# A change to a kernel

A Trainium2 kernel in raw Bass. Each change is traced through the code before it is run; then its result is given, and at the end why.

## The kernel

This version passes the check below. Parts that the changes do not touch are left out, as marked.

~~~python
from contextlib import ExitStack
import numpy as np
import concourse.bass as bass
from concourse import mybir
dt = mybir.dt
F32, F16, BF16, F8 = dt.float32, dt.float16, dt.bfloat16, dt.float8e4
I32, U16, U8 = dt.int32, dt.uint16, dt.uint8
ALU = mybir.AluOpType
ACT = mybir.ActivationFunctionType
# ... lines 10 to 19 stand in the diff
def build_program(nc, x, src, dst, et, g_w, g_ih, g_hh, g_bih, g_bhh, c_w0, c_b0, c_w1, c_b1,
                  r_w, r_self, m_win, m_bin, m_rw, m_rb, m_ww, m_wb, m_w1, m_b1, m_w2, m_b2,
                  m_cw, m_cb, m_wout, m_bout, out):
    N, D = x.shape
    E = src.shape[0]
    NT = -(-N // P)
    NP = NT * P
    TAIL = N - (NT - 1) * P
    NW = -(-N // WN)
    NG = -(-NW // GW)
    NWP = NG * GW
    NC = NWP * WN
    U = SLOTS * GW
# ... lines 33 to 39 stand in the diff
    EC = E // EP
# ... lines 41 to 47 left out
    done = {k: top.enter_context(nc.semaphore(f"done_{k}")) for k in ("pe", "dve", "act", "pool")}
    count = {k: 0 for k in done}
    def tick(k, inst):
        count[k] += 1
        inst.then_inc(done[k], 1)
        return done[k], count[k]
    seen = {k: {} for k in engines}
    def need(k, *tokens):
        for t in tokens:
            if t is None:
                continue
            if isinstance(t, list):
                need(k, *t)
                continue
            sem, value = t
            if seen[k].get(sem.name, 0) < value:
                engines[k].wait_ge(sem, value)
                seen[k][sem.name] = value
    slots = {}
    def dma(k, name, out_, in_, **kw):
        if name not in slots:
            slots[name] = [top.enter_context(nc.semaphore(f"dma_{name}")), 0]
        s = slots[name]
        engines[k].dma_start(out_, in_, **kw).then_inc(s[0], 16)
        s[1] += 16
        return s[0], s[1]
    def gather(name, out_, table, idx):
# ... lines 75 to 77 left out
        nc.gpsimd.indirect_dma_start(out=out_, out_offset=None, in_=table,
                                     in_offset=bass.IndirectOffsetOnAxis(ap=idx, axis=0)).then_inc(s[0], 16)
        s[1] += 16
        return s[0], s[1]
    def V(inst):
        return tick("dve", inst)
    def S(inst):
        return tick("act", inst)
    def G(inst):
        return tick("pool", inst)
    def T(inst):
        return tick("pe", inst)
    def scope():
        return ExitStack()
    made = []
    def sbuf(ctx, name, shape, dtype):
        made.append(name)
        return ctx.enter_context(nc.sbuf_tensor(f"{name}_{len(made)}", shape, dtype))
    def barrier():
        nc.all_engine_barrier()
    vec, act, pool, pe, sp = nc.vector, nc.scalar, nc.gpsimd, nc.tensor, nc.sync
# ... lines 99 to 101 left out
    pd = nc.dram_tensor("packed_counts", (NP, NP), I32).ap()
    sd = nc.dram_tensor("packed_sym", (NP, NP), I32).ap()
    deg_row = nc.dram_tensor("deg_row", (N,), F32).ap()
# ... lines 105 to 112 left out
    xpark = nc.dram_tensor("x_parked", (P, NT * D), F32).ap()
    bank = [top.enter_context(nc.psum_tensor(f"bank{i}", [P, BANK], F32)) for i in range(8)]
    A = sbuf(top, "counts", [P, NT, NC], F8)
    ident = sbuf(top, "ident", [P, P], F32)
    ones_bf = sbuf(top, "ones_bf", [P, 1], BF16)
# ... lines 118 to 120 left out
    xn = sbuf(top, "x_nodes", [P, NT, D], F32)
    t_ones = V(vec.memset(ones_f[:], 1.0))
    t_onesb = V(vec.memset(ones_bf[:], 1.0))
# ... lines 124 to 129 left out
    t_x = [dma("sp", "x_tail", xn[0:TAIL, NT - 1, :], x[full:N, :])]
    for i0 in range(0, NT - 1, 4):
        t_x.append(dma("sp", f"x_{i0}", xn[:, i0:i0 + 4, :],
                       x[i0 * P:(i0 + 4) * P, :].rearrange("(i p) f -> p i f", p=P)))
    with scope() as c1:
        thr = sbuf(c1, "thr", [P, WB], F32)
        row = sbuf(c1, "row", [P, WB], I32)
        with scope() as c0:
# ... lines 138 to 164 left out
            t_lb = dma("sp", "last_in", lastb[:], bass.AP(last_dram.tensor, 0, [[0, P], [1, NLG]]))
# ... lines 166 to 175 left out
            barrier()
# ... lines 177 to 179 left out
        with scope() as c0:
# ... lines 181 to 186 left out
            def v(inst):
                need("dve", V(inst))
# ... lines 189 to 213 left out
            free = [None] * 8
# ... lines 215 to 232 left out
            barrier()
        HC = 2 * WCOL
        cols = sbuf(c1, "cols", [P, HC, U], BF16)
# ... lines 236 to 250 stand in the diff
        strip_free = [None, None]
        strip_tok = []
        packed_out = []
        for g in range(NG):
            q = g % 2
            sc = [scal[:, i, g].rearrange("p j w -> p (j w)")[:, None, :] for i in range(3)]
# ... lines 257 to 260 left out
            t_oh = V(vec.tensor_tensor(oh_w[q][:], oh_s[q][:], sc[2].to_broadcast([P, P, U]), ALU.mult))
            need("pe", t_oh)
# ... lines 263 to 269 stand in the diff
            for w in range(GW):
                ab = AB[w // 4]
# ... lines 272 to 278 stand in the diff
                ho = bank[hk][:, (w % 2) * HC:(w % 2 + 1) * HC]
                for j in range(SLOTS):
# ... lines 281 to 285 left out
                    t_h = pe.matmul(ho, oh_w[q][:, :, u], oh_c[q][:, :, u], start=(j == 0), stop=(j == SLOTS - 1))
# ... lines 287 to 295 left out
                if w % 4 == 3:
                    need("act", t_pa)
# ... lines 298 to 330 stand in the diff
        return ap[0:full, :].rearrange("(i p) f -> p i f", p=P), ap[full:N, :]
    bank_free = [None] * 8
    scale_tmp = {}
    fast = True
    def feature_pair(ctx, name, width=D):
# ... lines 336 to 341 stand in the diff
    def now(k):
        return done[k], count[k]
    def v(inst):
        t_ = V(inst)
        need("dve", t_)
        return t_
# ... lines 348 to 352 left out
        return P if i < NT - 1 else TAIL
# ... lines 354 to 390 stand in the diff
            need("act", T(tt))
# ... lines 392 to 398 stand in the diff
        c, cw = ch
        need("pe", bank_free[bk])
        for i in range(NT):
# ... lines 402 to 408 stand in the diff
                              start=(i == 0 and part == 0), stop=(i == NT - 1 and part == 1))
        return T(m)
# ... lines 411 to 419 left out
    def add_to_x(bk, ch, tok):
        r_, i0, n_ = chunk_rows(ch)
        need("dve", tok)
        o = xn[0:r_, i0:i0 + n_, :]
        bank_free[bk] = V(vec.tensor_tensor(o, o, bank[bk][0:r_, 0:n_ * P].rearrange("p (i f) -> p i f", f=D), ALU.add))
        return bank_free[bk]
    def split_from_bank(bk, h16, ch, tok, scale):
        r_, i0, n_ = chunk_rows(ch)
# ... lines 428 to 432 left out
        hi, lo = (h16[0:r_, part, i0:i0 + n_, :] for part in range(2))
# ... lines 434 to 436 left out
        bank_free[bk] = V(vec.scalar_tensor_tensor(lo, s3, scale, hi, ALU.mult, ALU.subtract))
# ... lines 438 to 444 left out
    def weight_maxima(ctx):
        NLAY, PIECE = m_w1.shape[0], 2048
        part = wide_scales["part"]
        stage = sbuf(ctx, "w_stage", [P, PIECE], F32)
        t0 = v(vec.memset(part[:], 0.0))
# ... lines 450 to 462 left out
    def make_lists(ctx):
# ... lines 464 to 478 left out
        barrier()
    loop_sems = []
    def scatter_sum(nm, target, passes):
        if not loop_sems:
            loop_sems.extend(top.enter_context(nc.semaphore("loop_" + k)) for k in ("dve", "pe", "feat", "sum", "put"))
        s_dve, s_pe, s_feat, s_sum, s_put = loop_sems
        with scope() as c:
# ... lines 486 to 516 left out
            for from_, to_ in passes:
                barrier()
# ... lines 519 to 521 left out
                barrier()
                with nc.Fori(0, ET) as t_:
# ... lines 524 to 528 left out
                    vec.tensor_copy(wide_[:], sf[:, 0:1].to_broadcast([P, P])).then_inc(s_dve, 1)
                    pool.wait_ge(s_dve, 2)
                    pool.indirect_dma_start(out=msg[:], out_offset=None, in_=feat,
                                            in_offset=bass.IndirectOffsetOnAxis(ap=gi[:], axis=0)).then_inc(s_feat, 16)
                    pool.indirect_dma_start(out=cur[:], out_offset=None, in_=target,
                                            in_offset=bass.IndirectOffsetOnAxis(ap=si[:], axis=0)).then_inc(s_sum, 16)
# ... lines 535 to 537 left out
                    vec.tensor_scalar(eq[:], bank[0][:, 0:P], sf[:, 0:1], None, ALU.is_equal).then_inc(s_dve, 1)
                    vec.wait_ge(s_dve, 5)
                    vec.tensor_tensor(before[:], eq[:], low[:], ALU.mult).then_inc(s_dve, 1)
                    vec.wait_ge(s_dve, 6)
                    vec.tensor_reduce(rep[:], before[:], axis=AX.X, op=ALU.max).then_inc(s_dve, 1)
                    vec.wait_ge(s_dve, 7)
                    vec.scalar_tensor_tensor(before[:, 0:1], spare[:], sf[:, 0:1], rep[:], ALU.subtract, ALU.mult).then_inc(s_dve, 1)
                    vec.wait_ge(s_dve, 8)
                    vec.tensor_tensor(wi[:], before[:, 0:1], sf[:], ALU.add).then_inc(s_dve, 1)
# ... lines 547 to 551 left out
                    vec.tensor_tensor(new[:], bank[1][:, 0:P], cur[:], ALU.add).then_inc(s_dve, 1)
                    pool.wait_ge(s_dve, 10)
                    pool.indirect_dma_start(out=target, out_offset=bass.IndirectOffsetOnAxis(ap=wi[:], axis=0),
                                            in_=new[:], in_offset=None).then_inc(s_put, 16)
# ... lines 556 to 558 left out
                    barrier()
# ... lines 560 to 562 left out
                    barrier()
            barrier()
    chunk_buf = {}
    def load_sums(bk, table, r0, ch, at_col=0):
        buf_ = chunk_buf["buf"]
        need("sp", chunk_buf.get("free"))
        R_, i0, n_ = chunk_rows(ch)
# ... lines 570 to 578 left out
        chunk_buf["free"] = T(m)
        return chunk_buf["free"]
# ... lines 581 to 597 stand in the diff
            need("sp", t)
            t = dma("sp", "deg_in", nd[:, 0, :], deg_row.rearrange("(p c) -> p c", p=EP))
# ... lines 600 to 608 left out
            barrier()
    def symmetric_steps(ctx):
        cuts = [(0, 7), (7, 6), (13, 6), (19, 6)]
        pieces = [(j, i0, n_) for j in range(NT) for i0, n_ in cuts]
        R = 3
        rs = [sbuf(ctx, f"sym_rows{r}", [P, 7 * P], I32) for r in range(R)]
        cs = [sbuf(ctx, f"sym_cols{r}", [P, 7, P], I32) for r in range(R)]
        pdv = pd.rearrange("(i p) n -> p i n", p=P)
        sdv = sd.rearrange("(i p) n -> p i n", p=P)
        rows_free, cols_free, loaded = [None] * R, [None] * R, {}
        def load(n):
            if n >= len(pieces):
                return
            j, i0, n_ = pieces[n]
            r = n % R
            need("sp", rows_free[r])
            t_r = dma("sp", f"sym_r{r}", rs[r][:, 0:n_ * P], pd[j * P:(j + 1) * P, i0 * P:(i0 + n_) * P])
            need("sp", cols_free[r])
            loaded[n] = t_r, dma("sp", f"sym_c{r}", cs[r][:, 0:n_, :], pdv[:, i0:i0 + n_, j * P:(j + 1) * P])
        load(0)
        load(1)
        for n, (j, i0, n_) in enumerate(pieces):
            r = n % R
            load(n + 2)
            yield
            t_r, t_c = loaded.pop(n)
            need("pe", t_r)
            need("dve", t_c)
            for g0 in range(0, n_, 4):
                k = 6 + (g0 // 4) % 2
                g = min(4, n_ - g0)
                need("pe", bank_free[k])
                for i in range(g):
                    m = pe.transpose(bank[k][:, i * P:(i + 1) * P], rs[r][:, (g0 + i) * P:(g0 + i + 1) * P].bitcast(F32), ident[:])
                t_t = rows_free[r] = T(m)
                need("dve", t_t)
                o = cs[r][:, g0:g0 + g, :].rearrange("p i n -> p (i n)").bitcast(U16)
                bank_free[k] = V(vec.tensor_tensor(o, o, bank[k][:, 0:g * P].bitcast(U16), ALU.add))
                if g0 + 4 < n_:
                    yield
            need("sp", bank_free[k], bank_free[6 + (k + 1) % 2])
# ... lines 650 to 661 stand in the diff
            wl = sbuf(c, "g_wl", [P, NL, D], F32)
# ... lines 663 to 665 left out
            t_wl = dma("act", "g_wl", wl[:], g_w.rearrange("l i o -> i l o"))
# ... lines 667 to 669 left out
            for n_, a in (("ih", g_ih), ("hh", g_hh)):
# ... lines 671 to 675 left out
                    m = pe.transpose(bank[7][:, b * P:(b + 1) * P], raw[:, b, :], ident[:])
# ... lines 677 to 702 stand in the diff
                bank_free[BM] = t_m = S(act.activation(m_, bank[BM][:, 0:cw], ACT.Copy))
                need("pe", bank_free[BR], bank_free[BZ], bank_free[BI], bank_free[BH])
# ... lines 705 to 710 stand in the diff
                t_i = T(pe.matmul(bank[BI][:, 0:cw], wt["ih"][:, 2, :], m_, start=True, stop=True))
                last_use[("pe", q)] = t_i
                need("act", t_r, last_use.get(("dve", q)))
                bank_free[BR] = t0 = S(act.activation(r_, bank[BR][:, 0:cw], ACT.Sigmoid, bias=bb[:, 2, 0:1]))
                need("act", t_z)
                bank_free[BZ] = t_zz = S(act.activation(z_, bank[BZ][:, 0:cw], ACT.Sigmoid, bias=bb[:, 2, 1:2]))
                need("dve", t0, t_hh)
                bank_free[BH] = v(vec.scalar_tensor_tensor(t_, bank[BH][:, 0:cw], bb[:, 1, 2:3], r_, ALU.add, ALU.mult))
                need("dve", t_i)
                bank_free[BI] = t0 = v(vec.tensor_tensor(t_, t_, bank[BI][:, 0:cw], ALU.add))
                need("act", t0)
                t0 = S(act.activation(n_, t_, ACT.Tanh, bias=bb[:, 0, 2:3]))
                need("dve", t0)
                v(vec.tensor_tensor(t_, h_, n_, ALU.subtract))
# ... lines 725 to 731 stand in the diff
                t0 = node_tiles_to_bank(BT, ht[:, c_:c_ + cw], CH[ci])
                if l == NL - 1:
                    add_to_x(BT, CH[ci], t0)
# ... lines 735 to 741 stand in the diff
                new = {}
# ... lines 743 to 756 stand in the diff
                        tiles_of(CH[LC - 1])[0][0]: last_two[0], tiles_of(CH[LC])[0][0]: last_two[1]})}
                else:
# ... lines 759 to 771 stand in the diff
            w01 = [sbuf(c, f"c_w{i}", [P, D], F32) for i in range(2)]
            b01 = sbuf(c, "c_b", [P, 2], F32)
            mx = sbuf(c, "c_mx", [P, len(CH)], F32)
            sc = sbuf(c, "c_sc", [P, 4], F32)
            buf = {n_: [sbuf(c, f"c_{n_}{i}", [P, BANK], F32) for i in range(2)] for n_ in ("ag", "t", "o")}
            ld = [dma("sp", "c_w0", w01[0][:], c_w0), dma("sp", "c_w1", w01[1][:], c_w1),
# ... lines 778 to 798 stand in the diff
                bank_free[2 + q] = t0 = S(act.activation(t_, bank[2 + q][:, 0:cw], ACT.Identity, bias=b01[:, 0:1]))
                need("dve", t0)
                use[("t", q)] = v(vec.tensor_tensor(y_, t_, dinv[:, c_:c_ + cw], ALU.mult))
# ... lines 802 to 807 stand in the diff
                q = ci % 2
# ... lines 809 to 816 left out
            sum_all(h16)
# ... lines 818 to 828 stand in the diff
                use[("ag", q)] = t0 = T(pe.matmul(bank[2 + q][:, 0:cw], w01[1][:], ag, start=True, stop=True))
# ... lines 830 to 834 left out
            barrier()
    def block_relations():
        PT = 5
        RW = BANK // 2
        WRING, RING = 4, 3
        ACT_PIECES = (3 * PT,)
# ... lines 841 to 847 stand in the diff
            ws = sbuf(c, "r_ws", [P, D], F32)
# ... lines 849 to 851 left out
            accb = sbuf(c, "r_accb", [P, 2, 4 * RW], BF16)
# ... lines 853 to 862 stand in the diff
            sdv = sd.rearrange("(i p) n -> p i n", p=P)
# ... lines 864 to 866 left out
            def finish_unit(ch, h, t_mm, t_acc, pair, q):
                c_, cw = ch
                ts = tiles_of(ch)
                if fast:
# ... lines 871 to 888 left out
                    r_, _, n_ = chunk_rows(ch)
# ... lines 890 to 942 left out
            def fetch(n):
                if n < len(pieces):
                    u, p0 = pieces[n]
                    c_, cw = units[u][0]
                    q = n % WRING
                    need("sp", *use.get(("wd", q), ()))
                    ready[("wd", n)] = dma("sp", f"r_wd{q}", wd[q][:, :, 0:cw], sdv[:, p0:p0 + PT, c_:c_ + cw])
            def spread(n):
                if n >= len(pieces):
                    return
                u, p0 = pieces[n]
                (c_, cw), h = units[u]
                q, r, qa = n % WRING, n % RING, u % 2
                if p0 == 0:
                    need("pool", use.get(("acc", qa)))
                    need("pool", G(pool.memset(acc[qa][:], 0)))
                need("dve", ready.pop(("wd", n)))
# ... lines 960 to 966 stand in the diff
                    need("dve", use.get(("f8", r)))
                    t1_ = V(vec.tensor_copy(f8[r][:, :, 0:4 * cw], bytes_, saturate=False))
                need("pool", t0)
                for i in range(PT):
                    g_ = 0 if p0 + i < 13 else 1
                    t_acc[u] = G(pool.tensor_tensor(acc[qa][:, g_, 0:cw], acc[qa][:, g_, 0:cw], wd[q][:, i, 0:cw], ALU.add))
                    need("pool", t_acc[u])
                use[("wd", q)] = [t_acc[u], t1_]
                ready[("f8", n)] = t1_
            if not fast:
# ... lines 977 to 993 stand in the diff
                            m = pe.matmul(bank[pair[b]][:, 0:2 * cw], h16[:, part, p0 + i, :], f_[:, 2 * b:2 * b + 2, :],
# ... lines 995 to 1009 left out
            barrier()
    def block_experts():
        NLAY, H = m_rw.shape[0], m_win.shape[1]
        KB = H // P
        NWK, NSG = m_ww.shape[1], m_w1.shape[1]
        NE = NWK + NSG
        FB = m_w1.shape[3] // P
        with scope() as c:
            h2 = sbuf(c, "m_h", [P, NT, H], F32)
            bcast = sbuf(c, "m_bias", [P, NE * H], F32)
            agg = sbuf(c, "m_agg", [P, KB, BANK], F32)
# ... lines 1021 to 1024 left out
            sc = sbuf(c, "m_sc", [P, 4], F32)
# ... lines 1026 to 1045 left out
            power_scale(wmax[:], wsc[:], winv[:], wwork[:])
# ... lines 1047 to 1053 stand in the diff
                bin_ = sbuf(c0, "m_bin", [P, H], F32)
# ... lines 1055 to 1067 stand in the diff
                    bank_free[6 + q] = t0 = S(act.activation(xT[q][:, 0:n_ * P], bank[6 + q][:, 0:n_ * P], ACT.Copy))
# ... lines 1069 to 1076 left out
                barrier()
            with scope() as c0:
                h16 = feature_pair(c0, "m_h16", H)
                SL = 2 * BANK
# ... lines 1081 to 1088 stand in the diff
                spare = xroom[:, (NSH - 2) * BANK:NSH * BANK]
# ... lines 1090 to 1095 left out
                assert len(order) == NPC
# ... lines 1097 to 1105 stand in the diff
                    ld_r = [dma("act", "m_rw", rw[:, :, 0:NE], m_rw[l].rearrange("(k p) e -> p k e", p=P)),
# ... lines 1107 to 1111 left out
                    for k, (n_, e) in enumerate(order):
# ... lines 1113 to 1117 left out
                        else:
                            w_, nb = (m_w1, KB) if n_ == "w1" else (m_w2, FB)
# ... lines 1120 to 1143 left out
                    t0 = T(pe.matmul(bank[7][:, 0:1], ones_f[0:1, :], sc[0:1, 1:2], start=True, stop=True))
# ... lines 1145 to 1150 stand in the diff
                    v(vec.tensor_scalar(ks[:, 0:1], sc[:, 0:1], float(H), wmax[:, l:l + 1], ALU.mult, ALU.mult))
# ... lines 1152 to 1158 left out
                    t_h = []
                    if not fast:
                        t_h = [v(vec.tensor_scalar(h16, h2[:], sc[:, 1:2], None, ALU.mult))]
# ... lines 1162 to 1169 left out
                    t_agg = {}
                    def edges(ci):
                        c_, cw = CH[ci]
# ... lines 1173 to 1184 left out
                    def turn(ci):
                        c_, cw = CH[ci]
# ... lines 1187 to 1197 left out
                    def mean(ci):
                        c_, cw = CH[ci]
                        need("dve", use["t_invd"], use.get("agg"), use.get("agg16"))
# ... lines 1201 to 1207 stand in the diff
                        use["t_agg16"] = v(vec.scalar_tensor_tensor(agg16[:, 1, :, 0:cw], agg[:, :, 0:cw], sc[:, 1:2],
                                                                    agg16[:, 0, :, 0:cw], ALU.mult, ALU.subtract))
                    def route(ci):
# ... lines 1211 to 1219 left out
                        R_, _, n_ = chunk_rows(CH[ci])
# ... lines 1221 to 1229 left out
                        def wide(a):
                            return a[:, :, None].to_broadcast([R_, n_, NE])
# ... lines 1232 to 1366 left out
                    barrier()
                barrier()
            with scope() as c0:
# ... lines 1370 to 1376 left out
                for ci in range(len(CH)):
# ... lines 1378 to 1399 left out
                    i0, n_ = ts[0][0], len(ts)
# ... lines 1401 to 1405 left out
                barrier()
    def network():
        with scope() as c:
            if not fast:
                with scope() as c0:
# ... lines 1411 to 1418 stand in the diff
    room = A[:].rearrange("p i c -> p (i c)").bitcast(F32)
# ... lines 1420 to 1426 left out
    with nc.Else():
        count.update(at_branch)
        for n_, s in slots.items():
# ... lines 1430 to 1434 left out
        fast = False
# ... lines 1436 to 1455 left out
~~~

## The check

Each version is built for the chip and then run in the instruction-level simulator with its race detector on. The run must end, and the outputs must be finite and agree with the reference within bounds. A version can fail by a data race, a semaphore race, a deadlock, NaN or inf, wrong values, a read of memory that it has not written, or a refusal by the build. The simulator fills memory that was never written with NaN and refuses most reads of bytes that still belong to an earlier tile. The race detector takes semaphore waits and drains, with what follows from them, as order. Queue order serves between TensorE's matmuls and transposes, except in the row-tile case below; on another engine it does not order a compute instruction's write after an earlier compute instruction's read, whatever the distance. It also counts as data races, when nothing orders them, two engines on one PSUM bank and 32-partition quadrant, reads included; two matmuls from different row tiles of one tiling mode into one bank and quadrant; and two Pool instructions in which different Q7 cores both read or both write the same 16 partitions, the cores being counted from each operand's start partition. A wait on an engine's compute instruction covers its earlier compute instructions. Most reads of SBUF or PSUM bytes last written under another tensor's name are refused, padding included.

## Change 1, to the kernel above

~~~diff
--- before.py
+++ after.py
@@ -10,10 +10,11 @@
 AX = mybir.AxisListType
 P = 128
 BANK = 512
-WN = 4
+WN = 5
 SLOTS = 2
 ALIGN = 32
 GW = 8
+COUNT_SCALE = 0.25
 COUNT_MAX = 7
 EPS = 1e-5
 FIXED = 4096.0
@@ -33,7 +34,10 @@
     WB = -(-NWP // P)
     WCOL = WN * NT
     SLOTN = SLOTS * P
-    STRIP = P // WN // GW
+    STRIP = 4
+    SW = STRIP * GW * WN
+    NSTR = -(-NG // STRIP)
+    assert NSTR * SW == NP and 4 * WCOL <= BANK
     NREL = r_w.shape[0]
     CH = [(c, min(BANK, N - c)) for c in range(0, N, BANK)]
     EP = 125
@@ -236,15 +240,26 @@
         oh_s = [sbuf(c1, f"oh_s{i}", [P, P, U], BF16) for i in range(2)]
         oh_w = [sbuf(c1, f"oh_w{i}", [P, P, U], BF16) for i in range(2)]
         oh_c = [sbuf(c1, f"oh_c{i}", [P, HC, U], BF16) for i in range(2)]
-        strip = [sbuf(c1, f"strip{i}", [P, NT, P], I32) for i in range(2)]
-        sqsum = sbuf(c1, "sqsum", [P, NT, GW * WN], F32)
-        sq = sbuf(c1, "sq", [P, NT, GW * WN], F32)
-        t_am = G(pool.memset(sqsum[:], 0.0))
+        strip = [sbuf(c1, f"strip{i}", [P, NT, SW], I32) for i in range(2)]
+        codes, found = (sbuf(c1, n_, [P, NT, SW // 4], I32) for n_ in ("codes", "found"))
+        need("dve", V(vec.memset(codes[:], 0)))
+        degs = sbuf(c1, "degs", [1, NP], F32)
         t_cols = G(pool.iota(cols[:], pattern=[[1, HC], [0, U]], base=0, channel_multiplier=0,
                              allow_small_or_imprecise_dtypes=True))
         need("dve", t_cols)
-        need("pool", t_am)
-        AB, HB = (0, 1), (2, 3, 4, 5, 6, 7)
+        evacuated = {}
+        def with_strip(j, tok):
+            c_ = j * SW
+            w_ = min(SW, NC - c_)
+            need("pe", tok, free[DB])
+            for i in range(NT):
+                m = pe.matmul(bank[DB][0:1, 0:w_], ones_bf[:], A[:, i, c_:c_ + w_], start=(i == 0), stop=(i == NT - 1))
+            need("act", T(m))
+            free[DB] = S(act.activation(degs[:, c_:c_ + w_], bank[DB][0:1, 0:w_], ACT.Copy, scale=1.0 / COUNT_SCALE))
+            need("dve", tok)
+            o = codes[:, :, 0:w_ // 4]
+            v(vec.tensor_tensor(o, o, A[:, :, c_:c_ + w_].bitcast(I32), ALU.bitwise_or))
+        AB, HB, DB = (0, 1), (2, 3, 4, 5, 6), 7
         free = [None] * 8
         hb = 0
         used = [None, None]
@@ -263,7 +278,7 @@
             st = (g // STRIP) % 2
             if g % STRIP == 0:
                 need("act", strip_free[st])
-                if (g // STRIP) == NT - 1:
+                if (g // STRIP) == NSTR - 1:
                     need("dve", strip_free[st])
                     need("act", V(vec.memset(strip[st][:], 0)))
             a_toks = []
@@ -272,7 +287,7 @@
                 if w % 4 == 0:
                     need("pe", free[ab])
                 if w % 2 == 0:
-                    hk = HB[hb % 6]
+                    hk = HB[hb % 5]
                     hb += 1
                     need("pe", free[hk])
                 ao = bank[ab][:, (w % 4) * WCOL:(w % 4 + 1) * WCOL]
@@ -298,33 +313,37 @@
                     d0 = g * GW * WN + (w - 3) * WN
                     free[ab] = S(act.activation(
                         A[:, :, d0:d0 + 4 * WN].rearrange("p s x -> p x s"),
-                        bank[ab][:, 0:4 * WCOL].rearrange("p (x s) -> p x s", s=NT), ACT.Copy, saturate=False))
+                        bank[ab][:, 0:4 * WCOL].rearrange("p (x s) -> p x s", s=NT), ACT.Copy, scale=COUNT_SCALE,
+                        saturate=False))
             used[q] = (done["pe"], count["pe"])
             t_a_evac = (done["act"], count["act"])
             need("pool", t_a_evac)
-            ag = A[:, :, g * GW * WN:(g + 1) * GW * WN]
-            need("pool", G(pool.tensor_tensor(sq[:], ag, ag, ALU.mult)))
-            t_am = G(pool.tensor_tensor(sqsum[:], sqsum[:], sq[:], ALU.add))
-            need("pool", t_am)
+            if g % STRIP == 1 and g > STRIP:
+                with_strip(g // STRIP - 1, evacuated[g - 2])
+            evacuated[g] = t_a_evac
             if g % STRIP == STRIP - 1 or g == NG - 1:
                 j = g // STRIP
                 need("sp", t_a_evac)
-                strip_free[st] = dma("sp", f"strip{st}", pd.rearrange("(i p) n -> p i n", p=P)[:, :, j * P:(j + 1) * P],
+                strip_free[st] = dma("sp", f"strip{st}", pd.rearrange("(i p) n -> p i n", p=P)[:, :, j * SW:(j + 1) * SW],
                                      strip[st][:])
                 packed_out = [strip_free[0], strip_free[1]]
         chk = sbuf(c1, "chk", [P, 2], F32)
         chr_ = sbuf(c1, "chr", [1, 4], F32)
-        need("dve", t_am)
-        v(vec.tensor_reduce(chk[:, 0:1], sqsum[:], axis=AX.XY, op=ALU.max))
+        with_strip(NSTR - 1, evacuated[NG - 1])
+        need("sp", free[DB])
+        t_deg = dma("sp", "deg_out", deg_row.rearrange("(a n) -> a n", a=1), degs[:, 0:N])
+        v(vec.tensor_scalar(codes[:], codes[:], 6, 0x01010101, ALU.logical_shift_right, ALU.bitwise_and))
+        v(vec.tensor_copy(found[:].bitcast(F32), codes[:]))
+        v(vec.tensor_reduce(chk[:, 0:1], found[:].bitcast(F32), axis=AX.XY, op=ALU.max))
         need("pe", (done["dve"], count["dve"]))
         pe.matmul(bank[7][0:1, 0:1], hits[:], ones_f[:, 0:1], start=True, stop=True)
         t = T(pe.transpose(bank[6][0:1, 0:P], chk[:, 0:1], ident[:]))
         need("dve", t)
         v(vec.tensor_reduce(chr_[:, 0:1], bank[6][0:1, 0:P], axis=AX.X, op=ALU.max))
-        v(vec.tensor_scalar(chr_[:, 1:2], chr_[:, 0:1], float((COUNT_MAX + 1) ** 2), None, ALU.is_lt))
+        v(vec.tensor_scalar(chr_[:, 1:2], chr_[:, 0:1], 0.0, None, ALU.is_equal))
         v(vec.tensor_scalar(chr_[:, 2:3], bank[7][0:1, 0:1], float(E), None, ALU.is_equal))
         v(vec.tensor_tensor(flag[:], chr_[:, 1:2], chr_[:, 2:3], ALU.mult))
-        need("sp", *packed_out)
+        need("sp", t_deg, *packed_out)
         barrier()
     def node_rows(ap):
         full = (NT - 1) * P
@@ -336,6 +355,8 @@
         if fast:
             return sbuf(ctx, name, [P, 2, NT, width], F16)
         return sbuf(ctx, name, [P, NT, width], F32)[:]
+    def count_scale():
+        return COUNT_SCALE if fast else 1.0
     def sum_all(nm):
         if not fast:
             scatter_sum(nm, sums, [("src", "to_dst")])
@@ -354,37 +375,64 @@
     def tiles_of(ch):
         c, cw = ch
         return [(c // P + k, k) for k in range(-(-cw // P))]
-    def layer_norm(hn):
-        with scope() as c:
-            sq_ = sbuf(c, "ln_sq", [P, NT, D], F32)
-            st_ = sbuf(c, "ln_st", [P, 3, NT], F32)
-            need("dve", *t_x)
-            v(vec.tensor_reduce(st_[:, 0, :], xn[:], axis=AX.X, op=ALU.add))
-            v(vec.tensor_scalar(st_[:, 0, :], st_[:, 0, :], 1.0 / D, None, ALU.mult))
-            v(vec.tensor_tensor(hn[:], xn[:], st_[:, 0, :, None].to_broadcast([P, NT, D]), ALU.subtract))
-            need("act", now("dve"))
-            need("dve", S(act.activation(sq_[:], hn[:], ACT.Square)))
-            v(vec.tensor_reduce(st_[:, 1, :], sq_[:], axis=AX.X, op=ALU.add))
-            v(vec.tensor_scalar(st_[:, 1, :], st_[:, 1, :], 1.0 / D, EPS, ALU.mult, ALU.add))
-            need("act", now("dve"))
-            need("dve", S(act.activation(st_[:, 2, :], st_[:, 1, :], ACT.Sqrt)))
-            v(vec.reciprocal(st_[:, 2, :], st_[:, 2, :]))
-            v(vec.tensor_tensor(hn[:], hn[:], st_[:, 2, :, None].to_broadcast([P, NT, D]), ALU.mult))
-            v(vec.tensor_scalar(hn[:], hn[:], 0.0, None, ALU.max))
-            barrier()
-    def split_fixed(h16, hn):
-        if not fast:
-            return [v(vec.tensor_scalar(h16, hn[:], FIXED, None, ALU.mult))]
-        need("act", now("dve"))
-        need("dve", S(act.activation(h16[:, 0], hn[:], ACT.Copy, scale=FIXED)))
-        return [v(vec.scalar_tensor_tensor(h16[:, 1], hn[:], FIXED, h16[:, 0], ALU.mult, ALU.subtract))]
-    def to_feature_rows(ht, hn, width=N):
+    LT = 4
+    def layer_norm(ctx, hn, h16=None, residual=False, among=()):
+        groups = [slice(i, min(i + LT, NT)) for i in range(0, NT, LT)]
+        sq_ = [sbuf(ctx, f"ln_sq{i}", [P, LT, D], F32) for i in range(2)]
+        st_ = sbuf(ctx, "ln_st", [P, 3, NT], F32)
+        need("dve", *t_x)
+        tok, t_hn, t_h = {}, {}, {}
+        def wide(g, r):
+            return st_[:, r, groups[g], None].to_broadcast([P, groups[g].stop - groups[g].start, D])
+        def square(g):
+            return sq_[g % 2][:, 0:groups[g].stop - groups[g].start, :]
+        def center(g):
+            s = groups[g]
+            v(vec.tensor_reduce(st_[:, 0, s], xn[:, s, :], axis=AX.X, op=ALU.add))
+            v(vec.tensor_scalar(st_[:, 0, s], st_[:, 0, s], 1.0 / D, None, ALU.mult))
+            need("act", v(vec.tensor_tensor(hn[:, s, :], xn[:, s, :], wide(g, 0), ALU.subtract)), tok.get(("sum", g - 2)))
+            tok[("sq", g)] = S(act.activation(square(g), hn[:, s, :], ACT.Square))
+        def variance(g):
+            s = groups[g]
+            need("dve", tok[("sq", g)])
+            tok[("sum", g)] = v(vec.tensor_reduce(st_[:, 1, s], square(g), axis=AX.X, op=ALU.add))
+            need("act", v(vec.tensor_scalar(st_[:, 1, s], st_[:, 1, s], 1.0 / D, EPS, ALU.mult, ALU.add)))
+            tok[("sd", g)] = S(act.activation(st_[:, 2, s], st_[:, 1, s], ACT.Sqrt))
+        def scale(g):
+            s = groups[g]
+            need("dve", tok[("sd", g)])
+            v(vec.reciprocal(st_[:, 2, s], st_[:, 2, s]))
+            t_hn[g] = v(vec.scalar_tensor_tensor(hn[:, s, :], hn[:, s, :], 0.0, wide(g, 2), ALU.max, ALU.mult))
+            if h16 is not None and fast:
+                need("act", t_hn[g])
+                tok[("hi", g)] = S(act.activation(h16[:, 0, s, :], hn[:, s, :], ACT.Copy, scale=FIXED))
+        def low(g):
+            s = groups[g]
+            if h16 is not None:
+                if fast:
+                    need("dve", tok[("hi", g)])
+                    t0 = v(vec.scalar_tensor_tensor(h16[:, 1, s, :], hn[:, s, :], FIXED, h16[:, 0, s, :], ALU.mult, ALU.subtract))
+                    t0 = [tok[("hi", g)], t0]
+                else:
+                    t0 = [v(vec.tensor_scalar(h16[:, s, :], hn[:, s, :], FIXED, None, ALU.mult))]
+                t_h.update({i: t0 for i in range(s.start, s.stop)})
+            if residual:
+                v(vec.tensor_tensor(xn[:, s, :], xn[:, s, :], hn[:, s, :], ALU.add))
+        stages = [center, variance, scale, low]
+        for x_ in range(len(groups) + len(stages) - 1):
+            if x_ in among:
+                among[x_]()
+            for y_, stage in enumerate(stages):
+                if 0 <= x_ - y_ < len(groups):
+                    stage(x_ - y_)
+        return t_hn, t_h
+    def to_feature_rows(ht, hn, t_hn):
         toks = []
-        for i0 in range(0, NT, 4):
-            k = 6 + (i0 // 4) % 2
-            need("pe", bank_free[k], now("dve"))
+        for i0 in range(0, NT, LT):
+            k = 6 + (i0 // LT) % 2
+            need("pe", bank_free[k], t_hn[i0 // LT])
             w_ = 0
-            for i in range(i0, min(i0 + 4, NT)):
+            for i in range(i0, min(i0 + LT, NT)):
                 r_ = rows_of(i)
                 tt = pe.transpose(bank[k][:, w_:w_ + r_], hn[0:r_, i, :], ident[0:r_, 0:r_])
                 w_ += r_
@@ -392,7 +440,7 @@
             bank_free[k] = S(act.activation(ht[:, i0 * P:i0 * P + w_], bank[k][:, 0:w_], ACT.Copy))
             toks.append(bank_free[k])
         return toks[-1]
-    def sum_edges(bk, h16, ch, tok, before=None, aside=None):
+    def sum_edges(bk, h16, ch, tok, before=None, aside=None, gate=None):
         if not fast:
             need("pe", *tok.values())
             return load_sums(bk, sums, 0, ch)
@@ -402,7 +450,9 @@
             if before and i in before:
                 before[i]()
             need("pe", tok[i])
-            if aside is not None and i % 2 == 1 and cw == BANK:
+            if gate is not None and i in (3, 7, 11, 15, 19):
+                step(gate)
+            if aside is not None and i % 3 == 2:
                 step(aside)
             for part in range(2):
                 m = pe.matmul(bank[bk][:, 0:cw], h16[:, part, i, :], A[:, i, c:c + cw],
@@ -581,17 +631,8 @@
     def degrees():
         with scope() as c1:
             nd = sbuf(c1, "nd", [EP, 3, N // EP], F32)
-            if fast:
-                degs = sbuf(c1, "degs", [1, N], F32)
-                for ci, (c, cw) in enumerate(CH):
-                    need("pe", bank_free[ci % 8])
-                    for i in range(NT):
-                        m = pe.matmul(bank[ci % 8][0:1, 0:cw], ones_bf[:], A[:, i, c:c + cw], start=(i == 0), stop=(i == NT - 1))
-                    need("dve", T(m))
-                    t = bank_free[ci % 8] = V(vec.tensor_copy(degs[:, c:c + cw], bank[ci % 8][0:1, 0:cw]))
-                need("sp", t)
-                t = dma("sp", "deg_out", deg_row.rearrange("(a n) -> a n", a=1), degs[:])
-            else:
+            t = None
+            if not fast:
                 scatter_sum(None, sums, [("src", "to_dst")])
                 t = dma("sp", "deg_out", deg_row.rearrange("(p c) -> p c", p=EP),
                         bass.AP(sums.tensor, 0, [[N // EP * D, EP], [D, N // EP]]), allow_slow_non_contiguous=True)
@@ -650,12 +691,12 @@
             cols_free[r] = dma("sp", f"sym_o{r}", sdv[:, i0:i0 + n_, j * P:(j + 1) * P], cs[r][:, 0:n_, :])
         scale_tmp["sym"] = [t for t in cols_free]
         yield
+    aside = {}
     def step(bg):
         next(bg, None)
     def block_gru():
         with scope() as c:
             hn = sbuf(c, "g_hn", [P, NT, D], F32)
-            layer_norm(hn)
             NL = g_w.shape[0]
             h16 = [feature_pair(c, f"g_h16{i}") for i in range(2)]
             ht = sbuf(c, "g_ht", [P, N], F32)
@@ -677,26 +718,22 @@
                 t_tr = T(m)
                 need("act", t_tr)
                 bank_free[7] = t_w = S(act.activation(wt[n_][:], bank[7][:, 0:3 * P].rearrange("p (b o) -> p b o", b=3), ACT.Copy))
+            t_hn, tok = layer_norm(c, hn, h16[0], residual=True)
             need("dve", *t_b)
             t_bb = v(vec.tensor_tensor(bb[:, 2, :], bb[:, 0, :], bb[:, 1, :], ALU.add))
-            v(vec.tensor_tensor(xn[:], xn[:], hn[:], ALU.add))
             v(vec.memset(h16[1][:, :, NT - 1, :] if fast else h16[1][:, NT - 1, :], 0.0))
-            t_h = split_fixed(h16[0], hn)
-            t_ht = to_feature_rows(ht, hn)
-            need("pe", t_wl, t_w, t_ht)
-            need("act", t_bb)
-            need("dve", t_ht)
             buf = {n_: [sbuf(c, f"g_{n_}{i}", [P, BANK], F32) for i in range(2)] for n_ in ("ag", "m", "r", "z", "t", "n")}
-            bg = symmetric_steps(c) if fast else iter(())
+            bg = aside["steps"]
             BR, BZ, BI, BH, BM, BT = 2, 3, 4, 5, 6, 7
             last_use = {}
-            def gate(ci, l, t_agg):
+            def gate(ci, l, t_agg, new):
                 c_, cw = CH[ci]
                 q = ci % 2
                 ag, m_, r_, z_, t_, n_ = (buf[b][q][:, 0:cw] for b in ("ag", "m", "r", "z", "t", "n"))
                 h_ = ht[:, c_:c_ + cw]
                 need("act", t_agg, last_use.get(("pe", q)))
-                bank_free[q] = t0 = S(act.activation(ag, bank[q][:, 0:cw], ACT.Copy, scale=1.0 / FIXED))
+                bank_free[q] = t0 = S(act.activation(ag, bank[q][:, 0:cw], ACT.Copy, scale=1.0 / FIXED / count_scale()))
+                yield
                 need("pe", t0, bank_free[BM])
                 t0 = T(pe.matmul(bank[BM][:, 0:cw], wl[:, l, :], ag, start=True, stop=True))
                 need("act", t0)
@@ -705,6 +742,7 @@
                 pe.matmul(bank[BR][:, 0:cw], wt["hh"][:, 0, :], h_, start=True, stop=False)
                 pe.matmul(bank[BZ][:, 0:cw], wt["hh"][:, 1, :], h_, start=True, stop=False)
                 t_hh = T(pe.matmul(bank[BH][:, 0:cw], wt["hh"][:, 2, :], h_, start=True, stop=True))
+                yield
                 need("pe", t_m)
                 t_r = T(pe.matmul(bank[BR][:, 0:cw], wt["ih"][:, 0, :], m_, start=False, stop=True))
                 t_z = T(pe.matmul(bank[BZ][:, 0:cw], wt["ih"][:, 1, :], m_, start=False, stop=True))
@@ -725,7 +763,7 @@
                 need("dve", t_zz)
                 v(vec.tensor_tensor(t_, t_, z_, ALU.mult))
                 last_use[("dve", q)] = t0 = v(vec.tensor_tensor(h_, t_, n_, ALU.add))
-                return t0
+                new[ci] = t0
             def finish(ci, l, t_new, toks):
                 need("pe", t_new)
                 c_, cw = CH[ci]
@@ -735,7 +773,6 @@
                 else:
                     t0 = split_from_bank(BT, h16[(l + 1) % 2], CH[ci], t0, FIXED)
                     toks.update({i: t0 for i, _ in tiles_of(CH[ci])})
-            tok = {i: t_h for i in range(NT)}
             LC = len(CH) - 1
             for l in range(NL):
                 toks = {}
@@ -743,14 +780,20 @@
                 cur, nxt = h16[l % 2], h16[(l + 1) % 2]
                 if l == 0 or not fast:
                     sum_all(cur)
-                    t_agg = {0: sum_edges(0, cur, CH[0], tok, aside=bg)}
+                    t_agg = {0: sum_edges(0, cur, CH[0], tok)}
+                if l == 0:
+                    t_ht = to_feature_rows(ht, hn, t_hn)
+                    need("pe", t_wl, t_w, t_ht)
+                    need("act", t_bb)
+                    need("dve", t_ht)
                 for ci in range(len(CH)):
+                    cell = gate(ci, l, t_agg[ci], new)
                     if ci < LC:
-                        t_agg[ci + 1] = sum_edges((ci + 1) % 2, cur, CH[ci + 1], tok, aside=bg)
-                    new[ci] = gate(ci, l, t_agg[ci])
+                        t_agg[ci + 1] = sum_edges((ci + 1) % 2, cur, CH[ci + 1], tok, aside=bg, gate=cell)
+                    for _ in cell:
+                        pass
                     if 0 < ci < LC:
                         finish(ci - 1, l, new[ci - 1], toks)
-                    step(bg)
                 last_two = [lambda c=c: finish(c, l, new[c], toks) for c in (LC - 1, LC)]
                 if fast and l < NL - 1:
                     t_agg = {0: sum_edges(0, nxt, CH[0], toks, aside=bg, before={
@@ -759,13 +802,10 @@
                     last_two[0]()
                     last_two[1]()
                 tok = toks
-            for _ in bg:
-                pass
             barrier()
     def block_gcn():
         with scope() as c:
             hn = sbuf(c, "c_hn", [P, NT, D], F32)
-            layer_norm(hn)
             h16 = feature_pair(c, "c_h16")
             yt = sbuf(c, "c_yt", [P, N], F32)
             dinv = sbuf(c, "c_dinv", [P, N], F32)
@@ -778,21 +818,20 @@
                   dma("act", "c_b0", b01[:, 0:1], c_b0.rearrange("(p a) -> p a", a=1)),
                   dma("act", "c_b1", b01[:, 1:2], c_b1.rearrange("(p a) -> p a", a=1)),
                   dma("sp", "c_dinv", dinv[:], bass.AP(dinv_row.tensor, 0, [[0, P], [1, N]]))]
-            t_h = split_fixed(h16, hn)
+            _, tok = layer_norm(c, hn, h16)
             for k in ("pe", "act", "dve"):
                 need(k, *ld)
             use = {}
             sum_all(h16)
-            tok = {i: t_h for i in range(NT)}
             t_agg = {0: sum_edges(0, h16, CH[0], tok)}
             for ci, (c_, cw) in enumerate(CH):
                 if ci + 1 < len(CH):
-                    t_agg[ci + 1] = sum_edges((ci + 1) % 2, h16, CH[ci + 1], tok)
+                    t_agg[ci + 1] = sum_edges((ci + 1) % 2, h16, CH[ci + 1], tok, aside=aside["steps"])
                 q = ci % 2
                 ag, t_ = buf["ag"][q][:, 0:cw], buf["t"][q][:, 0:cw]
                 y_ = yt[:, c_:c_ + cw]
                 need("act", t_agg[ci], use.get(("ag", q)), use.get(("t", q)))
-                bank_free[q] = t0 = S(act.activation(ag, bank[q][:, 0:cw], ACT.Copy, scale=1.0 / FIXED))
+                bank_free[q] = t0 = S(act.activation(ag, bank[q][:, 0:cw], ACT.Copy, scale=1.0 / FIXED / count_scale()))
                 need("pe", t0, bank_free[2 + q])
                 use[("ag", q)] = t0 = T(pe.matmul(bank[2 + q][:, 0:cw], w01[0][:], ag, start=True, stop=True))
                 need("act", t0)
@@ -802,6 +841,7 @@
                 v(vec.tensor_reduce(mx[:, ci:ci + 1], y_, axis=AX.X, op=ALU.max, apply_absolute_value=True))
             v(vec.tensor_reduce(sc[:, 0:1], mx[:], axis=AX.X, op=ALU.max))
             power_scale(sc[:, 0:1], sc[:, 1:2], sc[:, 2:3], sc[:, 3:4])
+            v(vec.tensor_scalar(sc[:, 3:4], sc[:, 2:3], 1.0 / count_scale(), None, ALU.mult))
             t_h = [(done["pe"], count["pe"])]
             toks = {}
             for ci, (c_, cw) in enumerate(CH):
@@ -818,11 +858,11 @@
             t_agg = {0: sum_edges(0, h16, CH[0], toks)}
             for ci, (c_, cw) in enumerate(CH):
                 if ci + 1 < len(CH):
-                    t_agg[ci + 1] = sum_edges((ci + 1) % 2, h16, CH[ci + 1], toks)
+                    t_agg[ci + 1] = sum_edges((ci + 1) % 2, h16, CH[ci + 1], toks, aside=aside["steps"])
                 q = ci % 2
                 ag, o_ = buf["ag"][q][:, 0:cw], buf["o"][q][:, 0:cw]
                 need("dve", t_agg[ci], use.get(("ag", q)))
-                bank_free[q] = v(vec.scalar_tensor_tensor(ag, bank[q][:, 0:cw], sc[:, 2:3], yt[:, c_:c_ + cw],
+                bank_free[q] = v(vec.scalar_tensor_tensor(ag, bank[q][:, 0:cw], sc[:, 3:4], yt[:, c_:c_ + cw],
                                                           ALU.mult, ALU.add))
                 t0 = v(vec.tensor_tensor(ag, ag, dinv[:, c_:c_ + cw], ALU.mult))
                 need("pe", t0, bank_free[2 + q])
@@ -841,7 +881,6 @@
         CR = [(c, min(RW, N - c)) for c in range(0, N, RW)]
         with scope() as c:
             hn = sbuf(c, "r_hn", [P, NT, D], F32)
-            layer_norm(hn)
             h16 = feature_pair(c, "r_h16")
             ht = sbuf(c, "r_ht", [P, N], F32)
             wr = sbuf(c, "r_w", [P, NREL, D], F32)
@@ -853,10 +892,10 @@
             dg = sbuf(c, "r_dg", [P, 2, 4], F32)
             ags = sbuf(c, "r_ags", [P, 4, RW], F32)
             ld = [dma("sp", "r_wr", wr[:], r_w.rearrange("r i o -> i r o")), dma("sp", "r_ws", ws[:], r_self)]
-            t_h = split_fixed(h16, hn)
-            t_ht = to_feature_rows(ht, hn)
-            need("pe", t_h, t_ht, t_onesb, now("dve"), *ld)
+            need("pe", t_onesb, *ld)
             if not fast:
+                t_hn, t_h = layer_norm(c, hn, h16)
+                need("pe", to_feature_rows(ht, hn, t_hn))
                 both = [("src", "to_type_dst"), ("dst", "to_type_src")]
                 scatter_sum(None, degs8, both)
                 scatter_sum(h16, sums, both)
@@ -960,7 +999,7 @@
                 t0 = v(vec.tensor_scalar(wd[q][:, :, 0:cw], wd[q][:, :, 0:cw], 4 * h, 0x0F0F0F0F,
                                          ALU.logical_shift_right, ALU.bitwise_and))
                 bytes_ = wd[q][:, :, 0:cw].bitcast(U8)
-                if p0 in ACT_PIECES:
+                if p0 in ACT_PIECES or n < 2:
                     need("act", t0, use.get(("f8", r)))
                     t1_ = S(act.activation(f8[r][:, :, 0:4 * cw], bytes_, ACT.Copy, saturate=False))
                 else:
@@ -977,17 +1016,20 @@
                 for ch, h in units:
                     for _ in finish_unit(ch, h, None, None, (0, 1), 0):
                         pass
-            for n in range(3):
-                fetch(n)
-            spread(0)
-            spread(1)
+            else:
+                for n in range(3):
+                    fetch(n)
+                t_hn, t_h = layer_norm(c, hn, h16, among={3: lambda: spread(0), 4: lambda: spread(1)})
             for n, (u, p0) in enumerate(pieces):
                 (c_, cw), h = units[u]
                 pair = (0, 1) if u % 2 == 0 else (2, 3)
                 r = n % RING
                 fetch(n + 3)
                 need("pe", bank_free[pair[0]], bank_free[pair[1]], ready.pop(("f8", n)))
+                if n == 2:
+                    need("pe", to_feature_rows(ht, hn, t_hn))
                 for i in range(PT):
+                    need("pe", t_h[p0 + i])
                     f_ = f8[r][:, i, 0:4 * cw].rearrange("p (n k) -> p k n", k=4)
                     for part in range(2):
                         for b in range(2):
@@ -1047,7 +1089,7 @@
             bank_free[6] = bank_free[7] = now("dve")
             with scope() as c0:
                 hn = sbuf(c0, "m_hn", [P, NT, D], F32)
-                layer_norm(hn)
+                t_hn, _ = layer_norm(c0, hn)
                 need("sp", now("dve"))
                 t_park = dma("sp", "park", xpark, xn[:].rearrange("p i f -> p (i f)"))
                 win = sbuf(c0, "m_win", [P, H], F32)
@@ -1055,13 +1097,13 @@
                 xT = [sbuf(c0, f"m_xT{i}", [P, BANK], F32) for i in range(2)]
                 ld = [dma("act", "m_win", win[:], m_win),
                       dma("act", "m_bin", bin_[:], bass.AP(m_bin.tensor, m_bin.offset, [[0, P], [1, H]]))]
-                need("pe", now("dve"), *ld)
+                need("pe", *ld)
                 need("dve", *ld)
                 xt_free = [None, None]
-                for i0 in range(0, NT, 4):
-                    q = (i0 // 4) % 2
-                    n_ = min(4, NT - i0)
-                    need("pe", bank_free[6 + q])
+                for i0 in range(0, NT, LT):
+                    q = (i0 // LT) % 2
+                    n_ = min(LT, NT - i0)
+                    need("pe", bank_free[6 + q], t_hn[i0 // LT])
                     for k in range(n_):
                         m = pe.transpose(bank[6 + q][:, k * P:(k + 1) * P], hn[:, i0 + k, :], ident[:])
                     need("act", T(m), xt_free[q])
@@ -1081,8 +1123,6 @@
                 NPC = 2 * NSG + NWK // 2
                 wroom = sbuf(c0, "m_weights", [P, NPC, SL], F32)
                 b1 = sbuf(c0, "m_b1", [P, NSG * FB], F32)
-                b1s = sbuf(c0, "m_b1s", [P, NSG * FB], F32)
-                ks = sbuf(c0, "m_ks", [P, 8], F32)
                 NSH = 6
                 xroom = xn[:].rearrange("p i f -> p (i f)")
                 sh = [xroom[:, i * BANK:(i + 1) * BANK].bitcast(F16) for i in range(NSH)]
@@ -1097,9 +1137,11 @@
                 wtmp = sbuf(c0, "m_wtmp", [P, 2 * H], F32)
                 tmp = [wtmp[:, i * H:(i + 1) * H] for i in range(2)]
                 invd = sbuf(c0, "m_invd", [P, BANK], F32)
-                lg = sbuf(c0, "m_lg", [P, 4, NE + 1], F32)
-                rt = [sbuf(c0, f"m_rt{i}", [P, 4, NE], F32) for i in range(5)]
-                sm = sbuf(c0, "m_sm", [P, 10, 4], F32)
+                rt = [sbuf(c0, f"m_rt{i}", [P, 4, NE], F32) for i in range(4)]
+                small = xroom[:, NSH * BANK:]
+                lg = small[:, 0:4 * (NE + 1)].rearrange("p (t e) -> p t e", e=NE + 1)
+                sm = small[:, 36:76].rearrange("p (s t) -> p s t", t=4)
+                b1s, ks = small[:, 76:76 + NSG * FB], small[:, 92:100]
                 gates = [sbuf(c0, f"m_g{i}", [P, 4, NE], F32) for i in range(2)]
                 v(vec.memset(rw[:, KB:2 * KB, NE:NE + 1], 0.0))
                 for l in range(NLAY):
@@ -1145,6 +1187,7 @@
                     need("dve", t0)
                     v(vec.tensor_copy(sc[:, 0:1], bank[7][:, 0:1]))
                     power_scale(sc[:, 0:1], sc[:, 1:2], sc[:, 2:3], sc[:, 3:4])
+                    v(vec.tensor_scalar(sc[:, 3:4], sc[:, 2:3], 1.0 / count_scale(), None, ALU.mult))
                     bank_free[6] = bank_free[7] = now("dve")
                     need("act", now("dve"))
                     need("dve", ld_b1)
@@ -1201,7 +1244,7 @@
                         for kb in range(KB):
                             need("dve", t_agg[(ci, kb)])
                             bank_free[kb] = use["invd"] = v(vec.scalar_tensor_tensor(
-                                agg[:, kb, 0:cw], bank[kb][:, 0:cw], sc[:, 2:3], invd[:, 0:cw], ALU.mult, ALU.mult))
+                                agg[:, kb, 0:cw], bank[kb][:, 0:cw], sc[:, 3:4], invd[:, 0:cw], ALU.mult, ALU.mult))
                         need("act", now("dve"), use.get("agg16"))
                         t0 = S(act.activation(agg16[:, 0, :, 0:cw], agg[:, :, 0:cw], ACT.Copy, scale=sc[:, 1:2]))
                         need("dve", t0)
@@ -1411,8 +1454,14 @@
                     make_lists(c0)
                 chunk_buf["buf"] = room[:, 0:4 * D].rearrange("p (i f) -> p i f", f=D)
             degrees()
-            block_gru()
-            block_gcn()
+            with scope() as c0:
+                aside["steps"] = symmetric_steps(c0) if fast else iter(())
+                step(aside["steps"])
+                block_gru()
+                block_gcn()
+                for _ in aside["steps"]:
+                    pass
+                barrier()
             wide_scales["part"] = sbuf(c, "w_part", [P, 4, m_w1.shape[0], 2], F32)
             block_relations()
             block_experts()
~~~

### Trace

1. Diff by hunk.
- Constants: `WN` 4 to 5, new `COUNT_SCALE = 0.25`.
- Shapes: `STRIP = 4`, `SW`, `NSTR` and an assert.
- Count phase: `strip` widened; `codes`, `found`, `degs` replace `sqsum`, `sq`; `with_strip` uses bank 7 (`DB`); `HB` loses bank 7.
- Strip and `hk` hunks: `NSTR - 1` and `hb % 5`.
- Evacuation: ACT writes `A` with a scale; the Pool squares go; `with_strip` calls, `deg_out` and a bit test are added.
- `count_scale`; `layer_norm` in groups of `LT`; `to_feature_rows` takes `t_hn`; `sum_edges` takes `gate`.
- `degrees`: the matmuls are removed.
- GRU: `gate` becomes a generator. GCN: symmetric steps run aside, and `sc[:, 3:4]` appears. Relations: the norm is interleaved with `spread`. Experts: small tiles move into `xroom`, and scales go through `sc[:, 3:4]`.
- Network: `symmetric_steps` has a scope over GRU and GCN.

2. Sizes. `cuts` ends at 25, so NT = 25 and NP = 3200. N is a multiple of `EP = 125` between 3073 and 3200, so N = 3125. With WN = 5, NW = 625, NG = 79, NWP = 632, NC = 3160 and WCOL = 125. SW = 4·8·5 = 160 and NSTR = 20, so 20·160 = 3200 = NP, and 4·125 = 500 fits 512; the assert holds. HC = 250, and two `ho` slices fill 500 columns of a bank.

3. Does the count phase fit SBUF? `A` takes 79,000 bytes, `xn` 12,800, strips 32,000, `codes` and `found` 8,000, `degs` 12,800, `cols` 8,000, `oh_c` 16,000, and `oh_s` with `oh_w` 16,384: 184,984 in all. `scal` adds at most 15,168, giving about 200,150 of about 212,800. Some lists are left out, so no exact total is possible; nothing printed overflows.

4. Is the overflow test right? Count 1 becomes 0.25 and count 7 becomes 1.75, below 2.0. In e4m3 with bias 7, 2.0 has exponent 8, whose top bit is bit 6 of the byte. Thus count 8 sets bit 6 and counts 0 to 7 do not. OR over strips, shift by 6 and mask 0x01010101 leave nonzero exactly on overflow, and `is_equal` 0.0 turns that into the flag. The last strip has w_ = 3160 − 3040 = 120, so codes columns 30 to 39 keep the memset zero: `need("dve", V(vec.memset(codes[:], 0)))`.

5. Which strips does `with_strip` see? g = 5 gives j = 0 and `evacuated[3]`, the last group of strip 0. g = 41 gives j = 9 and `evacuated[39]`. g = 77 gives j = 18 and `evacuated[75]`. After the loop j = 19 uses `evacuated[78]`. Each token follows its strip's ACT writes of `A`, and columns 0 to 3159 of `degs` are written before `degs[:, 0:N]` is read. The read side is ordered by `need("sp", free[DB])`.

6. Bank 7 inside the loop: `need("pe", tok, free[DB])` makes the next strip's matmuls wait for ACT's copy, and `need("act", T(m))` holds ACT until the group ends. `HB` no longer contains 7, so no other group uses it there. This reuse is ordered.

7. Does bank 7 stay ordered after the loop? The final `with_strip(NSTR - 1, evacuated[NG - 1])` issues 25 matmuls to `bank[DB][0:1, 0:120]`, then ACT runs `act.activation(degs[:, c_:c_ + w_], bank[DB][0:1, 0:w_], ...)`. Let K be the ACT count in `evacuated[78]`; this activation is count K + 1. Its token goes to `free[DB]`, and after the loop the only printed wait on it is `need("sp", free[DB])`.

8. Next on PE: `need("pe", (done["dve"], count["dve"]))`, then `pe.matmul(bank[7][0:1, 0:1], hits[:], ones_f[:, 0:1], start=True, stop=True)`. What does that DVE count imply? DVE's last outside wait in this stretch is `need("dve", tok)` with tok = K. After it come the OR, the shift, the copy and the max reduce, all reading `A`, `codes` or `found`. None reads `degs` or waits for K + 1, so PE learns of ACT only up to K.

9. Could PE's own order close it? PE precedes the activation through `T(m)`; that orders matmul before read, not read before the next matmul. The next matmul writes partition 0, column 0 of bank 7, the very element ACT is reading. The Trainium skill's PSUM page states that a TensorE write and a ScalarE access to one bank and quadrant at once collide, and that the hardware does not arbitrate. The DVE chain probably takes longer than the short copy, but that is duration, not order; no semaphore links the two. The later `barrier()` comes after both instructions.

10. Were there waits in the removed lines? The old path went `need("pool", t_a_evac)`, the Pool sum, `need("dve", t_am)`, then PE, which covered ACT's final `A` evacuation. There was no later ACT reader of bank 7. The new degree copy adds one beyond that chain. Bank 6, used by the transpose, gets no degree copy; its other reader lines are left out.

11. Remaining places. `degrees` has t = None, which `need` skips; `deg_row` was covered by `need("sp", t_deg, ...)`. `layer_norm` reuses `sq_` only after `tok.get(("sum", g - 2))`, and `low` waits for `tok[("hi", g)]`. The `gate` generator is drained by `for _ in cell` before `finish` reads an earlier `new`. `small` spans 3200 − 3072 = 128 floats and its highest slice ends at 100. The space of GRU and GCN with the 21,504 bytes of symmetric buffers cannot be totalled from printed lines.

12. Forecast: the build plausibly succeeds, and the run should be stopped in the count phase, on the fast path every run takes before the branch. The race detector should report ACT's last degree read of bank 7 against PE's `hits` matmul, unordered on every schedule. Space in the later blocks is the lesser risk.

Verdict before the run: it fails with a data race (chance of passing: 5 in 100).

### Result

The version failed with a data race.

~~~text
PsumBankConflict: PSUM bank conflict (core 0): PE WRITE(bank7) and the earlier Activation READ(bank7) both use PSUM bank 7, partitions 0-31, and nothing orders them: the earlier instruction is Activation instruction #512 and engine PE is only synchronized with Activation instructions through #511.
Prior Instruction I-6253 : ACT Activation wait:S[done_pe]>=524 out=[dt.float32@degs_42_set+3040:[[3200, 1], [1, 120]]] in=[dt.float32@bank7_set:[[512, 1], [1, 120]], 0, 4, 0] func=ActivationFunctionType.Copy  update:S[done_act]++1
Current Instruction I-6266 :  PE Matmult wait:S[done_dve]>=313 out=[dt.float32@bank7_set:[[512, 1], [1, 1]]] in=[dt.float32@ones_f_4_set:[[128, 128], [1, 1]], dt.float32@hits_22_set:[[1, 128], [1, 1]]] start_tensor_calc=True stop_tensor_calc=True tile_size=(128, 32) tile_position=(0, 0) 
~~~

## Trying a fix

Steps 7 to 9 found this fault. Activation instruction #512 is the last degree copy, reading 120 columns of bank 7 into `degs` from 3040; PE's `hits` matmul waits only for `done_dve` at 313, which carries Activation through #511. PE must wait on `free[DB]` before writing bank 7.

~~~diff
--- before.py
+++ after.py
@@ -336,5 +336,5 @@
         v(vec.tensor_copy(found[:].bitcast(F32), codes[:]))
         v(vec.tensor_reduce(chk[:, 0:1], found[:].bitcast(F32), axis=AX.XY, op=ALU.max))
-        need("pe", (done["dve"], count["dve"]))
+        need("pe", (done["dve"], count["dve"]), free[DB])
         pe.matmul(bank[7][0:1, 0:1], hits[:], ones_f[:, 0:1], start=True, stop=True)
         t = T(pe.transpose(bank[6][0:1, 0:P], chk[:, 0:1], ident[:]))
~~~

`free[DB]` is the token of Activation #512, so the added wait orders the last degree read before PE writes bank 7. That activation depends only on PE matmuls already issued, so no cycle arises. The remaining risk is a second fault further on that the first hid: the interleaved norms, the small tiles in `xroom`, the symmetric steps across two blocks, or the space there, none of which this run reached. Chance of passing: 66 in 100.

The patched version passed the check.

The patched version passed, so the wait on `free[DB]` cures the race. It was not run on a chip. It gives up the unordered overlap of copy and matmul. The forecast lists space among the things "none of which this run reached"; that is false of space, because the build, which precedes the simulator, had already placed those buffers. Nor does the copy depend "only on PE matmuls": ACT's queue holds earlier waits such as `need("act", strip_free[st])`, all issued before.

## Why change 1 failed

The rule stands in the check: two engines on one PSUM bank and 32-partition quadrant, reads included, are a data race when nothing orders them; the Trainium skill's PSUM page adds that TensorE writing and ScalarE reading one bank and quadrant at once collide without arbitration. Before the change, Pool's wait on `t_a_evac` and DVE's on `t_am` put PE behind ACT's last evacuation, and no degree copy followed it. With nothing to order the new copy before the `hits` matmul, an overlap of the two on a chip could raise the collision error and give wrong data.

The trace in hindsight. One sentence of step 4 is false: columns 30 to 39 of `codes` do not keep the memset zero, because the 19 earlier strips have w_ = 160 and OR into all 40 columns; the last strip merely leaves those columns as they are. The overflow test is still right, and the verdict does not rest on that sentence. Steps 7 and 8 decided it, and they hold. Recounted: N = 3125, NG = 79, NSTR = 20, the last strip 3160 − 3040 = 120, and the listed buffers 184,984 bytes all hold. Step 3's `scal` size was a bound on a shape not printed, and step 10's bank 6 readers stand on left-out lines. The doubt in steps 3, 11 and 12 about space was settled once the failing version had been built and reached the simulator. The patched version passes with one wait added, which settles the checker's view of the other places in step 11, and of bank 6 as well.

To carry over. When a change adds a late read of a PSUM bank by another engine, follow its token to the next access of that bank and quadrant by a different engine; a wait on a third engine helps only if the instruction waited for is itself ordered, directly or through other waits, after this very read or a later compute instruction or drain of the reading engine.
